# A change to a kernel

A Trainium2 kernel in raw Bass. Each change is traced through the code before it is run; then its result is given, and at the end why.

## The inputs

From the reference program:

~~~python
kernel_name = 'mk_decoder_preln_d2_seqx_r4_38a69a'
~~~

The reference program's inputs, by name, type and shape:

~~~text
x: float32 [8, 256, 256]
ctx_768: float32 [8, 256, 192]
L0_attn_Wq: float32 [4, 256, 256]
L0_attn_bq: float32 [4, 256]
L0_attn_Wk: float32 [4, 256, 256]
L0_attn_bk: float32 [4, 256]
L0_attn_Wv: float32 [4, 256, 256]
L0_attn_bv: float32 [4, 256]
L0_attn_Wo: float32 [4, 256, 256]
L0_attn_bo: float32 [4, 256]
L0_attn_W1: float32 [4, 256, 1024]
L0_attn_b1: float32 [4, 1024]
L0_attn_W2: float32 [4, 1024, 256]
L0_attn_b2: float32 [4, 256]
L0_attn_g1: float32 [4, 256]
L0_attn_be1: float32 [4, 256]
L0_attn_g2: float32 [4, 256]
L0_attn_be2: float32 [4, 256]
L0_attn_gf: float32 [256]
L0_attn_bef: float32 [256]
L0_xattn_Wv: float32 [128, 256]
L0_xattn_bv: float32 [128]
L0_xattn_Wt: float32 [128, 192]
L0_xattn_bt: float32 [128]
L0_ffn_gate_w: float32 [256, 8]
L0_ffn_w0: float32 [256, 256]
L0_ffn_b0: float32 [256]
L0_ffn_w1: float32 [256, 256]
L0_ffn_b1: float32 [256]
L1_attn_in_proj_w: float32 [1024, 256]
L1_attn_in_proj_b: float32 [1024]
L1_attn_conv_w: float32 [512, 1, 4]
L1_attn_conv_b: float32 [512]
L1_attn_x_proj_w: float32 [96, 512]
L1_attn_dt_proj_w: float32 [512, 64]
L1_attn_dt_proj_b: float32 [512]
L1_attn_out_proj_w: float32 [256, 512]
L1_attn_out_proj_b: float32 [256]
L1_attn_A_log: float32 [512, 16]
L1_attn_D: float32 [512]
L1_xattn_Wq: float32 [256, 512]
L1_xattn_Wk: float32 [192, 512]
L1_xattn_Wv: float32 [192, 512]
L1_xattn_Wo: float32 [512, 256]
L1_xattn_bo: float32 [256]
L1_ffn_Wr: float32 [256, 8]
L1_ffn_br: float32 [8]
L1_ffn_W1: float32 [8, 256, 1024]
L1_ffn_b1: float32 [8, 1024]
L1_ffn_W2: float32 [8, 1024, 256]
L1_ffn_b2: float32 [8, 256]
~~~

## The kernel

This version passes the check below. Parts that the changes do not touch are left out, as marked.

~~~python
import numpy as np
import concourse.bass as bass
from concourse import mybir
from contextlib import ExitStack
F32 = mybir.dt.float32
BF16 = mybir.dt.bfloat16
I32 = mybir.dt.int32
I16 = mybir.dt.int16
ALU = mybir.AluOpType
ACT = mybir.ActivationFunctionType
AX = mybir.AxisListType.X
P = 128
B, S, D = 8, 256, 256
N = B * S
NT = N // P
KC = D // P
PAIRS = B // 2
TT = 4
# ... lines 19 to 25 left out
DI, NS, DTR, KCONV = 512, 16, 64, 4
# ... lines 27 to 33 left out
NE, EF, CAP = 8, 1024, N * 2 // 8
# ... lines 35 to 39 left out
SCALE = QD ** -0.5
ATTN_STEPS, FFN_STEPS = 9, 12
END_STEPS = 5
# ... lines 43 to 53 stand in the diff
    c[:, C_ID:C_ID + P] = np.eye(P)
    c[:, C_TRI:C_TRI + P] = i[None, :] >= i[:, None]
    c[:, C_STRICT:C_STRICT + P] = i[None, :] > i[:, None]
    c[:, C_ONES:C_ONES + P] = 1.0
    c[:, C_BD:C_BD + KC * P] = (i // HD)[:, None] == (np.arange(KC * P) // VA)[None, :]
    c[:, C_EVEN] = (i // HD) % 2 == 0
    c[:, C_MID] = DECAY_MID
# ... lines 61 to 66 stand in the diff
        self.eng, self.sem, self.base, self.n = eng, sem, 0, 0
    def loop(self, it, per):
        self.enter()
        self.per = per
        self.at(it * per)
    def enter(self):
        self.start = self.base + self.n
    def at(self, done):
        self.base, self.n = self.start + done, 0
    def end_loop(self, times):
        assert self.n == self.per, (self.n, self.per)
        self.base, self.n = self.start + times * self.per, 0
# ... lines 79 to 84 left out
    def after(self, ins):
        self.passed(self.mark(ins))
    def apart(self, ins):
        self.n += 1
        ins.then_inc(self.sem, 1)
        hold(self.eng, self.sem, self.base + self.n)
def hold(eng, sem, value):
    eng.wait_ge(sem, value)
    eng.sem_inc(HELD[0], 1)
# ... lines 94 to 108 left out
class Arena:
    def __init__(self, tile, at):
        self.tile, self.at, self.top = tile, at, at
    def __call__(self, *shape, rows=P):
        n = int(np.prod(shape))
        part = self.tile[0:rows, self.at:self.at + n]
        self.at += n
        if len(shape) == 2:
            part = part.rearrange("p (a b) -> p a b", a=shape[0])
        elif len(shape) == 3:
            part = part.rearrange("p (a b c) -> p a b c", a=shape[0], b=shape[1])
        return part
def decoder(nc, t, out):
    ctx = ExitStack()
    def sem(name):
        return ctx.enter_context(nc.semaphore(name))
    ts = bass.ts
    ARENA = 51 * 1024 + 576
    arena = ctx.enter_context(nc.sbuf_tensor("arena", [P, ARENA], F32))
    keep = Arena(arena, 0)
    xst = keep(NT, D)
    hst = keep(NT, D)
    const = keep(C_ALL)
    stats, mv, ve, rstd = keep(TT, 6), keep(TT, 2), keep(TT), keep(TT)
    lgall = keep(NT, 8)
    ident, tri = const[:, C_ID:C_ID + P], const[:, C_TRI:C_TRI + P]
    strict, ones = const[:, C_STRICT:C_STRICT + P], const[:, C_ONES:C_ONES + P]
    mhalf, slot0 = const[:, C_MHALF:C_MHALF + TT], const[:, C_SLOT:C_SLOT + 8]
# ... lines 137 to 180 left out
    lg, gmax, gsum, cmp8, cnt2, coef = a(TT, E0), a(TT), a(TT), a(TT, E0), a(2, TT), a(2, TT)
# ... lines 182 to 188 left out
    Bs, Cs = zip(*((a(NG, W), a(NG, W)) for _ in range(2)))
    units_at = a.at
    dA, uh = [a(NG, W) for _ in range(2)], [a(NG, W) for _ in range(2)]
    dA.append(a(NG, W))
    uh.append(xn.rearrange("p t d -> p (t d)").rearrange("p (n t) -> p n t", n=NG))
    def chunks_at(at):
        return arena[:, at:at + IC * W].rearrange("p (c t) -> p c t", c=IC)
    xpad = arena[:, units_at:units_at + IC * 2 * (S + KCONV - 1)].rearrange("p (c s t) -> p c s t", c=IC, s=2)
# ... lines 197 to 199 left out
    mx, nm, sm = a(4, 2), a(4, 2), a(TT, QH)
    pexp, pT = [a(2, S) for _ in range(2)], [a(4, P) for _ in range(2)]
# ... lines 202 to 210 stand in the diff
    weights_at = a.at
# ... lines 212 to 218 stand in the diff
    rows_back = nc.dram_tensor("rows_from_experts", (NE * CAP, D), F32, kind="Internal").ap()
    pa = [ctx.enter_context(nc.psum_tensor(f"pa{i}", [P, 512], F32)) for i in range(4)]
# ... lines 221 to 224 left out
    const_in, x_in = sem("const_in"), [sem(f"x_in{p}") for p in range(PAIRS)]
# ... lines 226 to 240 left out
    zero_ready, zeroed = sem("zero_ready"), sem("zeroed")
# ... lines 242 to 244 left out
    xn_ready, xc_ready, x_kept, xf_kept = sem("xn_ready"), sem("xc_ready"), sem("x_kept"), sem("xf_kept")
# ... lines 246 to 248 left out
        sem(n) for n in ("gate_done", "gl_ready", "ge_ready", "pair_done", "eb_ready", "sil_ready"))
    in_done, in_out, conv_ready, xs_ready, xp_done, xp_out = (
        sem(n) for n in ("in_done", "in_out", "conv_ready", "xs_ready", "xp_done", "xp_out"))
# ... lines 252 to 254 left out
        sem(n) for n in ("da_ready", "scan_done", "hc_ready", "ysum_done", "yg_ready", "proj_done"))
    qkv_done, qkv_out, s2_done, nm_ready, pexp_ready = (sem(n) for n in ("qkv_done", "qkv_out", "s2_done", "nm_ready", "pexp_ready"))
    pT_done, pT_out, av2_done, at2_ready, wo2_done = (sem(n) for n in ("pT_done", "pT_out", "av2_done", "at2_ready", "wo2_done"))
    route_done, wo2_out = sem("route_done"), sem("wo2_out")
# ... lines 259 to 262 left out
    soft_e_ready, soft_u_ready, abs_ready, relu_ready = sem("soft_e_ready"), sem("soft_u_ready"), sem("abs_ready"), sem("relu_ready")
    logits_ready, sel_ready, rank_done, lt_ready, gexp_ready, places_ready = (
# ... lines 265 to 271 stand in the diff
    W2_IN, CROSS_W_IN = 16 * 13, 16 * 6
    GROUPS = PAIRS + 4 * L * PAIRS + PAIRS
    TR2, XN = 8, 4
    def row(i, n):
        return vecs[:, i, :].unsqueeze(1).broadcast_to([P, n, D])
# ... lines 277 to 280 left out
    def _(sp):
        sp.dma_start(const, t["consts"]).then_inc(const_in, 16)
        for p in range(PAIRS):
            sp.dma_start(xst[:, TT * p:TT * p + TT, :],
                         t["x"][p * W:(p + 1) * W, :].rearrange("(t p) d -> p t d", p=P)).then_inc(x_in[p], 16)
        def layer_weights(l, first):
            def after(sem, per_pair):
                if not first:
                    sp.wait_ge(sem, l * PAIRS * per_pair)
# ... lines 290 to 296 left out
            sp.dma_start(vecs[:, V_BV:V_G1, :], t["rows"][l, V_BV:V_G1].partition_broadcast(P)).then_inc(bvo_in, 16)
# ... lines 298 to 300 left out
            sp.dma_start(vecs[:, V_G1:V_B2, :], t["rows"][l, V_G1:V_B2].partition_broadcast(P)).then_inc(ln1_in, 16)
# ... lines 302 to 306 left out
            if not first:
                sp.wait_ge(h_ready, 2 * PAIRS + 2 * l * PAIRS)
            sp.dma_start(vecs[:, V_B2:, :], t["rows"][l, V_B2:].partition_broadcast(P)).then_inc(ln2_in, 16)
        layer_weights(0, True)
        sp.wait_ge(zero_ready, 1)
        for q in range(4):
            sp.dma_start(rows_to.rearrange("(q p r) d -> q p (r d)", q=4, p=P)[q], zero).then_inc(zeroed, 16)
# ... lines 314 to 320 left out
        sp.dma_start(rows2, t["rows2"].partition_broadcast(P)).then_inc(w_in_2, 16)
# ... lines 322 to 332 left out
        def spread_rows(p, again):
# ... lines 334 to 339 left out
            for g in range(NS // NG):
# ... lines 341 to 345 left out
                for first, tile in ((0, Bs[g % 2]), (NS, Cs[g % 2])):
                    sp.dma_start(tile, bc_rows[first + g * NG:first + g * NG + NG, :].partition_broadcast(P)).then_inc(rows_in[g % 2], 16)
        context(0)
        spread_rows(0, False)
        for p in range(1, PAIRS):
# ... lines 351 to 376 stand in the diff
        sp.wait_ge(out_done, 16 * PAIRS)
    @block.gpsimd
    def _(pool):
        step = Steps(pool, pool_step)
        def deviations(n, c, k):
            hold(pool, var_ready, n)
# ... lines 383 to 385 left out
        hold(pool, const_in, 16)
# ... lines 387 to 389 left out
        nc.gpsimd.tensor_copy(hbuf, hst[:, 0:TT, :]).then_inc(hbuf_ready, 1)
# ... lines 391 to 395 left out
        def layer(n, attn, ffn, end=None):
# ... lines 397 to 399 left out
            if attn and ffn:
                hold(pool, h_ready, 2 * n + 2)
                hold(pool, tr_done, 6 * m + 2)
                nc.gpsimd.tensor_copy(hbuf, hst[:, ts(p, TT), :]).then_inc(hbuf_ready, 1)
# ... lines 404 to 409 left out
            if attn:
                hold(pool, bvo_in, 16 * la + 16)
                if ffn:
                    hold(pool, r1_ready, 2 * m + 2)
                nc.gpsimd.tensor_tensor(xb, hst[:, ts(p, TT), :], row(V_BO, TT), ALU.add).then_inc(xb_ready, 1)
            if ffn:
                hold(pool, ln2_in, 16 * lf + 16)
                for s in range(2):
                    hold(pool, y_ready, 2 * m + s + 1)
                    nc.gpsimd.tensor_tensor(two(yb, s), two(y, s), row(V_B2, 2), ALU.add).then_inc(yb_ready, 1)
                for s in range(2):
                    deviations(PAIRS + groups + 2 + s + 1, 2 * s, 2)
                if end is not None:
                    deviations(PAIRS + groups + 5, 0, TT)
        attention_and_ffn(pool, layer)
        step.at(L * PAIRS * 4 + PAIRS)
# ... lines 426 to 434 stand in the diff
                        half = slice(IC // 2, IC)
                        hold(pool, lost_ready, p + 1)
                        step.apart(nc.gpsimd.tensor_tensor(soft_e[:, half], soft_e[:, half], soft_r[:, half], ALU.mult))
                        nc.gpsimd.tensor_tensor(dt[:, half], dt[:, half], soft_e[:, half], ALU.add).then_inc(corrected, 1)
                        hold(pool, dt_ready, 2 * p + 2)
                        for one in dA:
                            nc.gpsimd.memset(one.rearrange("p n (s t) -> p (n s) t", s=2)[:, :, 0], 0.0).then_inc(starts_ready, 1)
                    deviations(GROUPS + groups + k + 1, 0, TT)
                hold(pool, xc_ready, p + 1)
                nc.gpsimd.tensor_copy(xst[:, ts(p, TT), :], xc).then_inc(x_kept, 1)
            if q is not None:
                deviations(GROUPS + groups + (5 if p is not None else 1), 0, TT)
# ... lines 447 to 472 stand in the diff
            m = n - 1
            def evacuate(k, dst, src):
                act.wait_ge(tr_done, 6 * n + k + 1)
                nc.scalar.copy(dst, src).then_inc(tr_out, 1)
            if attn:
                for k in range(KC):
                    evacuate(k, hT[:, k, :], pt[k][:, :])
                for j in range(2 * KC):
                    act.wait_ge(min_ready, 4 * n + j + 1)
                    nc.scalar.activation(expq[:, j, :], expq[:, j, :], ACT.Exp).then_inc(exp_ready, 1)
# ... lines 483 to 495 left out
            def weighed(tile):
                act.wait_ge(av_done, 4 * n + tile + 1)
                nc.scalar.copy(num[tile % 2], po[tile % 2][:, :].rearrange("p (b q) -> p b q", b=H // HB)).then_inc(num_out, 1)
            def attention_evacuated(s):
                evacuate(4 + s, attT[:, :, s * S:(s + 1) * S], pt[s][:, :].rearrange("p (k t) -> p k t", k=KC))
            if not ffn:
                act.wait_ge(zeroed, 16 * 4)
            if attn:
                weighed(0)
                weighed(1)
                act.wait_ge(numT_done, 4 * n + 1)
                weighed(2)
                act.wait_ge(numT_done, 4 * n + 2)
                weighed(3)
                attention_evacuated(0)
                attention_evacuated(1)
        attention_and_ffn(act, layer)
        a_ = nc.scalar.activation
        step = Steps(act, act_step)
# ... lines 515 to 520 stand in the diff
                    act.wait_ge(tr2_done, TR2 * p + k + s + 1)
                    nc.scalar.copy(xnT[:, :, s * S:(s + 1) * S], pt[s][:, :].rearrange("p (k t) -> p k t", k=KC)).then_inc(tr2_out, 1)
            def gated(c):
                act.wait_ge(in_done, 8 * p + IC + c + 1)
                a_(zs[:, c, :], gate_banks[c][:, :], ACT.Silu, bias=in_b[:, IC + c:IC + c + 1]).then_inc(in_out, 1)
# ... lines 526 to 546 left out
            def decay_value(i, stepped):
                step.passed(stepped)
                a_(past_start(dA[i % len(dA)]), past_start(steps16[i % 2]), ACT.Copy, scale=-1.0 / DECAY_STEPS, bias=DECAY_TOP).then_inc(da_ready, 1)
# ... lines 550 to 574 left out
            if p is not None:
                step.at(ACT_STEPS * p)
                for k, (i, full, square, norm, of) in enumerate(((1, tT, tsq, tn, pa[3][:, :]), (0, vT, vsq, vn, pa[2][:, 0:TT]))):
# ... lines 578 to 580 left out
                    a_(full, pa[i][:, :], ACT.Identity, bias=sim_b[:, i:i + 1]).then_inc(vt_ready, 1)
                    a_(square, pa[i][:, :], ACT.Square, bias=sim_b[:, i:i + 1]).then_inc(vt_ready, 1)
                    act.wait_ge(nrm_done, 2 * p + k + 1)
                    a_(norm, of, ACT.Sqrt).then_inc(nrm_ready, 1)
                input_transposed(2)
                act.wait_ge(gl_ready, p + 1)
                a_(lg, lg, ACT.Exp).then_inc(ge_ready, 1)
                for i in range(TT):
                    act.wait_ge(eb_ready, TT * p + i + 1)
                    a_(eb[:, i, :], eb[:, i, :], ACT.Silu).then_inc(sil_ready, 1)
                input_transposed(4)
                if q is not None:
                    act.wait_ge(xf_kept, q + 1)
# ... lines 594 to 597 left out
                for c in range(IC):
                    act.wait_ge(conv_ready, IC * p + c + 1)
                    a_(xs[:, c, :], xs[:, c, :], ACT.Silu).then_inc(xs_ready, 1)
# ... lines 601 to 607 left out
                for c in range(IC):
                    act.wait_ge(dtp_done, IC * p + c + 1)
                    a_(soft_e[:, c, :], pa[c][:, :], ACT.Abs, bias=dt_b[:, c:c + 1]).then_inc(abs_ready, 1)
                act.wait_ge(abs_ready, IC * p + IC)
                halves = [slice(0, IC // 2), slice(IC // 2, IC)]
                for half in halves:
                    a_(soft_e[:, half], soft_e[:, half], ACT.Exp, scale=-1.0).then_inc(soft_e_ready, 1)
                for k, half in enumerate(halves):
                    act.wait_ge(soft_u_ready, 2 * p + k + 1)
                    a_(soft_l[:, half], soft_d[:, half], ACT.Ln).then_inc(soft_ready, 1)
                stepped = decay_steps(0, decay_exp(0))
            for i in range(CROSS_SLOTS):
                if p is not None and i == UNITS + 2:
                    projected(0, 4)
                if p is not None and i < UNITS:
                    if i + 1 < UNITS:
                        exped = decay_exp(i + 1)
                    decay_value(i, stepped)
                    if i + 1 < UNITS:
# ... lines 627 to 632 stand in the diff
                projected(8, 12)
            if q is not None:
                for s in range(2):
# ... lines 636 to 643 stand in the diff
                    act.wait_ge(tr3_done, 4 * q + 2 * j + s + 1)
                    nc.scalar.copy(xgT[:, :, s * S:(s + 1) * S], pt[s][:, :].rearrange("p (k t) -> p k t", k=KC)).then_inc(tr3_out, 1)
                act.wait_ge(we_in[j], 64 * q + 64)
                for m in range(EF // P):
                    act.wait_ge(up3_done, 16 * q + 8 * j + m + 1)
                    a_(gTe[:, m, :], pa[m % 4][:, :], ACT.Gelu, bias=b1e[j][:, m:m + 1]).then_inc(gelu3_ready, 1)
    @block.vector
    def _(dve):
        step = Steps(dve, dve_step)
        v = nc.vector
        def normalise(n, c, src, dst):
            for i, one in enumerate(src):
                last = v.bn_stats(out=stats[:, c + i, :], in_=one)
# ... lines 657 to 668 left out
        def first_rows(p):
            step.at(p)
            at = [bass.ds(p * TT + i, 1) for i in range(TT)]
            normalise(p + 1, 0, [xst[:, j, :].rearrange("p a d -> p (a d)") for j in at],
                      [hst[:, j, :].rearrange("p a d -> p (a d)") for j in at]).then_inc(h_ready, 2)
# ... lines 674 to 681 left out
        def layer(n, attn, ffn, end=None):
# ... lines 683 to 692 left out
            def scaled(group, s, rows, dst, gamma):
                dve.wait_ge(rstd_ready, PAIRS + 4 * m + ended + group + 1)
# ... lines 695 to 698 left out
            if ffn:
                lf, pf = ffn
                dve.wait_ge(xb_ready, m + 1)
                dve.wait_ge(h_ready, 2 * PAIRS + 2 * m)
# ... lines 703 to 710 left out
                for s in range(2):
                    scaled(s, s, r1, y, V_G1)
                    v.tensor_tensor(two(y, s), two(y, s), row(V_BE1, 2), ALU.add).then_inc(y_ready, 1)
            if attn:
# ... lines 715 to 726 left out
                v.tensor_scalar(kE, kf, const[:, C_EVEN:C_EVEN + 1], None, ALU.mult).then_inc(keo_ready, 1)
                v.tensor_scalar(kO, kf, const[:, C_ODD:C_ODD + 1], None, ALU.mult).then_inc(keo_ready, 1)
# ... lines 729 to 740 left out
            def mask_scores(tile):
                if tile >= 2:
                    dve.wait_ge(av_done, 4 * n + tile - 1)
                for g in range(4):
                    i = 4 * tile + g
                    dve.wait_ge(sc_done, 16 * n + i + 1)
                    v.tensor_tensor(scm[:, i % 8, :, :], pa[g][:, :].rearrange("p (h q) -> p h q", h=4),
                                    tri.unsqueeze(1).broadcast_to([P, 4, P]), ALU.mult).then_inc(scm_ready, 1)
            def divide(tile):
# ... lines 750 to 753 left out
                v.tensor_tensor(att[:, tile, :].rearrange("p (h e) -> p h e", h=H), num[:, :, 0:HD],
                                den[:, tile, :].unsqueeze(2).broadcast_to([P, H, HD]), ALU.mult).then_inc(att_ready, 1)
# ... lines 756 to 761 left out
            def ffn_normalised(s):
                scaled(2 + s, s, r1, r1, V_G2)
                v.tensor_tensor(hst[:, bass.ds(pf * TT + 2 * s, 2), :], two(r1, s), row(V_BE2, 2), ALU.add).then_inc(h_ready, 1)
# ... lines 765 to 785 left out
            if end is not None:
                dve.wait_ge(w_in_2, W2_IN)
                hold(dve, h_ready, 2 * PAIRS + 2 * m + 2)
                rows_of = [hst[:, bass.ds(end * TT + i, 1), :].rearrange("p a d -> p (a d)") for i in range(TT)]
                pair = hst[:, ts(end, TT), :]
                step.after(normalise(PAIRS + 4 * m + ended + 5, 0, rows_of, rows_of))
                for gain, op in ((r_gf, ALU.mult), (r_bef, ALU.add)):
                    step.after(v.tensor_tensor(pair, pair, gain.unsqueeze(1).broadcast_to([P, TT, D]), op))
                step.after(v.tensor_tensor(xst[:, ts(end, TT), :], xst[:, ts(end, TT), :], pair, ALU.add))
            assert step.n == (ATTN_STEPS if attn else 0) + (FFN_STEPS if ffn else 0) + (END_STEPS if end is not None else 0)
        attention_and_ffn(dve, layer)
        step.at(L * PAIRS * (ATTN_STEPS + FFN_STEPS) + PAIRS * END_STEPS)
        dve.wait_ge(w_in_2, W2_IN)
        dve.wait_ge(a_exp, 1)
        dve.wait_ge(h_ready, LAYERS_DONE)
# ... lines 801 to 806 stand in the diff
            def wide(r, n):
                return r.unsqueeze(1).broadcast_to([P, n, r.shape[1]])
# ... lines 809 to 811 left out
            def cross(i):
                if i % 2 == 0 and i // 2 < 16:
                    u = i // 2
                    dve.wait_ge(s2_done, 16 * q + u + 1)
                    step.after(v.tensor_reduce(mx[:, u % 4, :], bank_score[:, :].rearrange("p (b j) -> p b j", b=2), AX, ALU.max))
                    v.tensor_scalar(nm[:, u % 4, :], mx[:, u % 4, :], -SCALE, None, ALU.mult).then_inc(nm_ready, 1)
                if i % 8 == 0 and i >= 8:
# ... lines 819 to 821 left out
                    v.tensor_tensor(at2.rearrange("p (h d) -> p h d", h=QH), bank_av[:, :].rearrange("p (h d) -> p h d", h=QH),
                                    sm[:, tile, :].unsqueeze(2).broadcast_to([P, QH, QD]), ALU.mult).then_inc(at2_ready, 1)
# ... lines 824 to 830 left out
            def drive(i):
# ... lines 832 to 836 left out
                v.tensor_tensor(uh[i % len(uh)], dtx[:, c, :].unsqueeze(1).broadcast_to([P, NG, W]), Bs[g % 2], ALU.mult).then_inc(u_ready, 1)
            def unit(i):
# ... lines 839 to 843 left out
                v.tensor_tensor_scan(h.rearrange(flat), decay.rearrange(flat), h.rearrange(flat), 0.0, ALU.mult, ALU.add).then_inc(scan_done, 1)
# ... lines 845 to 849 left out
                v.tensor_tensor(h, h, Cs[g % 2], ALU.mult).then_inc(hc_ready, 1)
            if p is not None:
# ... lines 852 to 872 left out
                v.tensor_tensor(lg, gates, gmax.unsqueeze(2).broadcast_to([P, TT, E0]), ALU.subtract).then_inc(gl_ready, 1)
# ... lines 874 to 893 left out
                if q is not None:
                    dve.wait_ge(xf_kept, q + 1)
                step.after(v.memset(xpad[:, :, :, 0:3], 0.0))
                for c in range(IC):
                    dve.wait_ge(in_out, 8 * p + c + 1)
                    dst = xs[:, c, :].rearrange("p (s t) -> p s t", s=2)
                    for tap in range(KCONV):
                        at = KCONV - 1 - tap
# ... lines 902 to 929 left out
                for k, half in enumerate(halves):
                    dve.wait_ge(soft_ready, 2 * p + k + 1)
                    step.after(v.scalar_tensor_tensor(soft_l[:, half], soft_d[:, half], 1.0, soft_l[:, half], ALU.is_gt, ALU.mult))
# ... lines 933 to 936 left out
                    v.tensor_tensor(dtx[:, half], dt[:, half], xs[:, half], ALU.mult).then_inc(dtx_ready, 1)
# ... lines 938 to 941 left out
            for i in range(UNITS):
                if p is not None:
# ... lines 944 to 949 stand in the diff
                for c in range(IC):
                    dve.wait_ge(ysum_done, UNITS * p + UNITS - IC + c + 1)
                    step.after(v.scalar_tensor_tensor(dtx[:, c, :], xs[:, c, :], skip[:, c:c + 1], pa[c][:, :], ALU.mult, ALU.add))
                    v.tensor_tensor(dtx[:, c, :], dtx[:, c, :], zs[:, c, :], ALU.mult).then_inc(yg_ready, 1)
            if q is not None:
                cross(UNITS)
            if p is not None:
# ... lines 957 to 959 left out
                v.tensor_tensor(xc, xc, wide(r_out, TT), ALU.add).then_inc(xc_ready, 1)
                dve.wait_ge(xc_ready, p + 1)
                normalised(4)
            if q is not None:
                cross(UNITS + 3)
                dve.wait_ge(wo2_out, 4 * q + 4)
                rows_of = [xst[:, bass.ds(q * TT + i, 1), :].rearrange("p a d -> p (a d)") for i in range(TT)]
                step.apart(v.tensor_tensor(xst[:, ts(q, TT), :], xst[:, ts(q, TT), :], wide(r_xo, TT), ALU.add))
                normalise(groups + (5 if p is not None else 1), 0, rows_of, [xr[:, i, :] for i in range(TT)]).then_inc(xr_ready, 1)
# ... lines 969 to 1014 stand in the diff
                if not first:
                    dve.wait_ge(ye_kept[j], 16 * q)
                for s in range(2):
                    dve.wait_ge(down3_done[j], 2 * q + s + 1)
                    v.tensor_tensor(two(ye[j], s), po[s][:, :].rearrange("p (t d) -> p t d", t=2),
                                    b2e[j].unsqueeze(1).broadcast_to([P, 2, D]), ALU.add).then_inc(ye_ready[j], 1)
        experts_out(0, True)
        with dve.Fori(1, NE // 2) as q:
            experts_out(q, False)
# ... lines 1024 to 1032 stand in the diff
        def transposed(dst, src):
            return nc.tensor.transpose(dst, src, ident)
        pe.wait_ge(const_in, 16)
        def layer(n, attn, ffn, end=None):
            m = n - 1
            def scores(tile):
                for e in range(4):
                    for g in range(4):
# ... lines 1041 to 1044 left out
                        last = mm(pa[g][:, ts(e, P)], keys, qf[ts(g, 32), c, ts(tile, P)], start=True, stop=True)
# ... lines 1046 to 1085 left out
            def up(half):
# ... lines 1087 to 1167 left out
            if attn:
# ... lines 1169 to 1178 left out
                project(0)
                weighed_transposed(3)
                attention_transposed(1)
# ... lines 1182 to 1187 stand in the diff
                for s in range(2):
                    if k:
                        pe.wait_ge(tr2_out, TR2 * p + k + s - 1)
# ... lines 1191 to 1195 left out
            def state_sum(i):
                g, c = i // IC, i % IC
                pe.wait_ge(hc_ready, UNITS * p + i + 1)
                for n in range(NG):
                    last = mm(pa[c][:, :], ident, uh[i % len(uh)][:, n, :], start=g == 0 and n == 0, stop=g == NS // NG - 1 and n == NG - 1)
# ... lines 1201 to 1271 left out
            if p is not None:
# ... lines 1273 to 1276 left out
                mm(pa[1][:, :], w_st[0:CT - P, 1, :], ctxT[0:CT - P, 1, :], start=False, stop=True).then_inc(vt_done, 1)
                pe.wait_ge(vt_ready, 4 * p + 2)
                mm(pa[3][:, :], ones, tsq, start=True, stop=True).then_inc(nrm_done, 1)
# ... lines 1280 to 1301 left out
                for m in range(2 * IC):
# ... lines 1303 to 1310 left out
                    for c in ((0,), (1,), (2, 3), ())[m - IC] if m >= IC else ():
# ... lines 1312 to 1317 left out
                        to_bc = mm(pt[1][0:BC, :], w_xp[:, c, DTR:], xs[:, c, :], start=c == 0, stop=c == IC - 1)
# ... lines 1319 to 1322 left out
                for c in range(IC):
                    mm(pa[c][:, :], w_dt[:, ts(c, P)], dtr, start=True, stop=True).then_inc(dtp_done, 1)
                pe.wait_ge(soft_e_ready, 2 * p + 2)
                pe.wait_ge(relu_ready, IC * p + IC)
            for i in range(UNITS + 1):
                if q is not None:
                    cross_scores(i)
                if p is not None and i:
# ... lines 1331 to 1336 stand in the diff
                pe.wait_ge(yg_ready, IC * p + IC)
                for s in range(2):
                    for i in range(2):
                        for c in range(IC):
                            last = mm(pa[s][:, ts(i, D)], dtx[:, c, ts(2 * s + i, P)], w_out[:, c, :], start=c == 0, stop=c == IC - 1)
# ... lines 1342 to 1353 left out
            if q is not None:
# ... lines 1355 to 1363 left out
                for i in range(TT):
                    for c in range(KC):
                        last = mm(po[0][:, ts(i, NE)], xrT[:, c, ts(i, P)], w_r[:, c, :], start=c == 0, stop=c == KC - 1)
                last.then_inc(route_done, 1)
# ... lines 1368 to 1377 stand in the diff
                for s in range(2):
                    if j:
                        pe.wait_ge(tr3_out, 4 * q + s + 1)
                    for c in range(KC):
                        for i in range(2):
                            last = transposed(pt[s][:, ts(2 * c + i, P)], xg[j][:, 2 * s + i, ts(c, P)])
                    last.then_inc(tr3_done, 1)
                pe.wait_ge(we_in[j], 64 * q + 64)
# ... lines 1386 to 1392 left out
                if j or not first:
                    pe.wait_ge(ye_ready[1 - j], 2 * q + 2 * j)
# ... lines 1395 to 1405 left out
def host_arrays(inputs):
    f = {k: np.asarray(a) for k, a in inputs.items()}
    c = np.ascontiguousarray
    rows = [f["L0_attn_" + n] for n in ("bv", "bo", "g1", "be1", "b2", "g2", "be2")]
# ... lines 1410 to 1450 left out
~~~

## The check

Each version is built for the chip and then run in the instruction-level simulator with its race detector on. The run must end, and the outputs must be finite and agree with the reference within bounds. A version can fail by a data race, a semaphore race, a deadlock, NaN or inf, wrong values, a read of memory that it has not written, or a refusal by the build. The simulator fills memory that was never written with NaN and refuses most reads of bytes that still belong to an earlier tile.

## Change 1, to the kernel above

~~~diff
--- before.py
+++ after.py
@@ -43,11 +43,13 @@
 SSM_STEPS, CROSS_STEPS = 55, 22
 ACT_STEPS = 2 * UNITS
 CROSS_SLOTS = 36
+ROUTED_EARLY = 43
 C_ID, C_TRI, C_STRICT, C_ONES, C_BD = 0, 128, 256, 384, 512
 C_EVEN = C_BD + KC * P
 C_ODD, C_MHALF, C_SLOT = C_EVEN + 1, C_EVEN + 2, C_EVEN + 6
 C_MID = C_SLOT + 8
-C_ALL = C_MID + 1
+C_LOWER = C_MID + 1
+C_ALL = C_LOWER + NE * NE
 def shape_constants():
     c = np.zeros((P, C_ALL), np.float32)
     i = np.arange(P)
@@ -61,6 +63,8 @@
     c[:, C_ODD] = (i // HD) % 2 == 1
     c[:, C_MHALF:C_MHALF + 4] = -0.5
     c[:, C_SLOT:C_SLOT + 8] = 512.0 * np.arange(8)
+    e = np.arange(NE)
+    c[:, C_LOWER:C_ALL] = (e[None, :] < e[:, None]).reshape(1, -1)
     return c
 class Steps:
     def __init__(self, eng, sem):
@@ -202,9 +206,11 @@
     at2, at2T = a(QI), a(QC, P)
     assert a.at <= EARLY, (a.at, EARLY)
     a = Arena(arena, STAGE)
-    cmp3, cnt, sel, top = a(NT, NE), a(NT, NE), a(NT, NE), [a(NT, NE) for _ in range(2)]
+    above, level = a(NT, NE, NE), a(NT, NE, NE)
+    cnt, sel, top = a(NT, NE), a(NT, NE), [a(NT, NE) for _ in range(2)]
     picked, before, rank = a(NT, NE), a(NT, NE), a(NT, NE)
     lt, gate, rk, base, over, place = ([a(NT) for _ in range(2)] for _ in range(6))
+    order, part, share = ([a(NT) for _ in range(2)] for _ in range(3))
     gexp = a(NT)
     into = [a(NT).bitcast(I32) for _ in range(2)]
     outof = [a(NT).bitcast(I32) for _ in range(2)]
@@ -212,7 +218,7 @@
     w1e, w2e = [a(KC, EF) for _ in range(2)], [a(EF // P, D) for _ in range(2)]
     b1e, b2e = [a(EF // P) for _ in range(2)], [a(D) for _ in range(2)]
     xg, xgT, gTe, ye = [a(TT, D) for _ in range(2)], a(KC, W), a(EF // P, W), [a(TT, D) for _ in range(2)]
-    back = arena[:, weights_at:weights_at + 2 * NT * D].rearrange("p (i d) -> p i d", d=D)
+    back = [a(NT, D) for _ in range(2)]
     assert a.at <= ARENA, a.at
     rows_to = nc.dram_tensor("rows_to_experts", (NE * CAP, D), F32, kind="Internal").ap()
     bc_rows = nc.dram_tensor("bc_rows", (BC, W), F32, kind="Internal").ap()
@@ -265,7 +271,8 @@
         sem(n) for n in ("logits_ready", "sel_ready", "rank_done", "lt_ready", "gexp_ready", "places_ready"))
     scattered, tr3_done, tr3_out, up3_done, gelu3_ready = (sem(n) for n in ("scattered", "tr3_done", "tr3_out", "up3_done", "gelu3_ready"))
     we_in, xg_in, down3_done, ye_ready, ye_kept = ([sem(f"{n}{j}") for j in range(2)] for n in ("we_in", "xg_in", "down3_done", "ye_ready", "ye_kept"))
-    back_in, final_ready = [sem(f"back_in{p}") for p in range(PAIRS)], sem("final_ready")
+    back_in = [[sem(f"back_in{k}_{p}") for p in range(PAIRS)] for k in range(2)]
+    order_ready, final_ready = sem("order_ready"), sem("final_ready")
     HELD[0] = sem("held")
     V_BV, V_BO, V_G1, V_BE1, V_B2, V_G2, V_BE2 = range(7)
     LAYERS_DONE = 2 * PAIRS * (L + 1)
@@ -351,26 +358,28 @@
             sp.wait_ge(qkv_done, 12 * p - 4)
             context(p)
             spread_rows(p, True)
-        sp.wait_ge(logits_ready, PAIRS)
-        for first in (True, False):
-            if first:
-                loads = ExitStack()
-                q = 0
-            else:
-                loads = sp.Fori(1, NE // 2)
-            with loads as at:
-                q = 0 if first else at
-                for j in range(2):
-                    if not first:
-                        sp.wait_ge(ye_ready[j], 2 * q)
-                    e = 2 * q + j
-                    sp.dma_start(w1e[j], t["L1_ffn_W1"][e].rearrange("(k p) n -> p k n", p=P)).then_inc(we_in[j], 16)
-                    sp.dma_start(b1e[j], t["b1e_cols"][e]).then_inc(we_in[j], 16)
-                    sp.dma_start(w2e[j], t["L1_ffn_W2"][e].rearrange("(m p) n -> p m n", p=P)).then_inc(we_in[j], 16)
-                    sp.dma_start(b2e[j], t["L1_ffn_b2"][e].partition_broadcast(P)).then_inc(we_in[j], 16)
-                    if first and j == 0:
-                        sp.wait_ge(scattered, 16 * 2 * NT)
-                    sp.dma_start(xg[j], rows_to[ts(e, CAP), :].rearrange("(t p) d -> p t d", p=P)).then_inc(xg_in[j], 16)
+        def expert_weights(e, j):
+            sp.dma_start(w1e[j], t["L1_ffn_W1"][e].rearrange("(k p) n -> p k n", p=P)).then_inc(we_in[j], 16)
+            sp.dma_start(b1e[j], t["b1e_cols"][e]).then_inc(we_in[j], 16)
+            sp.dma_start(w2e[j], t["L1_ffn_W2"][e].rearrange("(m p) n -> p m n", p=P)).then_inc(we_in[j], 16)
+            sp.dma_start(b2e[j], t["L1_ffn_b2"][e].partition_broadcast(P)).then_inc(we_in[j], 16)
+        def expert_rows(e, j):
+            sp.dma_start(xg[j], rows_to[ts(e, CAP), :].rearrange("(t p) d -> p t d", p=P)).then_inc(xg_in[j], 16)
+        def keep_rows(e, j):
+            sp.wait_ge(ye_ready[j], 2 * (e // 2) + 2)
+            sp.dma_start(rows_back[ts(e, CAP), :].rearrange("(t p) d -> p t d", p=P), ye[j]).then_inc(ye_kept[j], 16)
+        sp.wait_ge(xc_ready, PAIRS)
+        for j in range(2):
+            expert_weights(j, j)
+        sp.wait_ge(scattered, 16 * 2 * NT)
+        for j in range(2):
+            expert_rows(j, j)
+        for e in range(2, NE):
+            keep_rows(e - 2, e % 2)
+            expert_weights(e, e % 2)
+            expert_rows(e, e % 2)
+        for e in range(NE - 2, NE):
+            keep_rows(e, e % 2)
         for p in range(PAIRS):
             sp.wait_ge(final_ready, TT * p + TT)
             sp.dma_start(out[p * W:(p + 1) * W, :].rearrange("(t p) d -> p t d", p=P), xst[:, TT * p:TT * p + TT, :]).then_inc(out_done, 16)
@@ -426,9 +435,20 @@
         pool.sem_inc(x_kept, 1)
         pool.sem_inc(xf_kept, 1)
         step.enter()
+        def send_rows(first, end, places):
+            pool.wait_ge(zeroed, 16 * 4)
+            pool.wait_ge(places_ready, places)
+            pool.wait_ge(xf_kept, end // TT + 1)
+            for i in range(first, end):
+                for k in range(2):
+                    nc.gpsimd.indirect_dma_start(
+                        out=rows_to, out_offset=bass.IndirectOffsetOnAxis(ap=into[k][:, i:i + 1], axis=0), in_=hst[:, i, :], in_offset=None,
+                        bounds_check=NE * CAP - 1, oob_is_err=False).then_inc(scattered, 16)
         def mixer(p, q):
             groups = 0 if q is None else 5 * q + 4
             step.at(groups if q is None else groups + q + 1)
+            if p is None:
+                send_rows(0, NT - TT, 1)
             if p is not None:
                 for k in range(4):
                     if k == 3:
@@ -447,26 +467,17 @@
                 hold(pool, xr_ready, q + 1)
                 nc.gpsimd.tensor_copy(hst[:, ts(q, TT), :], xr).then_inc(xf_kept, 1)
         ssm_and_cross(pool, mixer)
-        pool.wait_ge(zeroed, 16 * 4)
-        pool.wait_ge(places_ready, 1)
-        pool.wait_ge(xf_kept, PAIRS + 1)
-        for i in range(NT):
-            for k in range(2):
+        send_rows(NT - TT, NT, 2)
+        for k in range(2):
+            for j in range(2):
+                pool.wait_ge(ye_kept[j], 16 * (NE // 2 - 1 + (1 - j if k == 0 else 1)))
+            pool.wait_ge(order_ready, 2)
+            rows = CAP * (NE - 1 + k)
+            for i in range(NT):
                 nc.gpsimd.indirect_dma_start(
-                    out=rows_to, out_offset=bass.IndirectOffsetOnAxis(ap=into[k][:, i:i + 1], axis=0), in_=hst[:, i, :], in_offset=None,
-                    bounds_check=NE * CAP - 1, oob_is_err=False).then_inc(scattered, 16)
-        with pool.Fori(0, NE // 2) as q:
-            for j in range(2):
-                hold(pool, ye_ready[j], 2 * q + 2)
-                nc.gpsimd.dma_start(rows_back[ts(2 * q + j, CAP), :].rearrange("(t p) d -> p t d", p=P), ye[j]).then_inc(ye_kept[j], 16)
-        for j in range(2):
-            pool.wait_ge(ye_kept[j], 16 * (NE // 2))
-        for i in range(NT):
-            for k in range(2):
-                nc.gpsimd.indirect_dma_start(
-                    out=back[:, 2 * i + k, :], out_offset=None, in_=rows_back,
+                    out=back[k][:, i, :], out_offset=None, in_=rows_back[0:rows, :],
                     in_offset=bass.IndirectOffsetOnAxis(ap=outof[k][:, i:i + 1], axis=0),
-                    bounds_check=NE * CAP - 1, oob_is_err=False).then_inc(back_in[i // TT], 16)
+                    bounds_check=rows - 1, oob_is_err=False).then_inc(back_in[k][i // TT], 16)
     @block.scalar
     def _(act):
         def layer(n, attn, ffn, end=None):
@@ -515,6 +526,9 @@
         act.wait_ge(w_in_2, W2_IN)
         a_(acol, acol, ACT.Exp).then_inc(a_exp, 1)
         step.enter()
+        def top_gates(first, end, ready):
+            act.wait_ge(lt_ready, ready)
+            a_(gexp[:, first:end], gexp[:, first:end], ACT.Exp).then_inc(gexp_ready, 1)
         def mixer(p, q):
             def input_transposed(k):
                 for s in range(2):
@@ -627,6 +641,8 @@
                         stepped = decay_steps(i + 1, exped)
                 if q is not None:
                     cross(i)
+                if p is None and i == 8:
+                    top_gates(0, NT - TT, 1)
             if p is not None:
                 projected(4, 8)
                 input_transposed(6)
@@ -636,8 +652,7 @@
                     act.wait_ge(xrT_done, 2 * q + s + 1)
                     nc.scalar.copy(xrT[:, :, s * S:(s + 1) * S], pt[s][:, :].rearrange("p (k t) -> p k t", k=KC)).then_inc(xrT_out, 1)
         ssm_and_cross(act, mixer)
-        act.wait_ge(lt_ready, 1)
-        a_(gexp, gexp, ACT.Exp).then_inc(gexp_ready, 1)
+        top_gates(NT - TT, NT, 2)
         with act.Fori(0, NE // 2) as q:
             for j in range(2):
                 for s in range(2):
@@ -801,6 +816,80 @@
         v.tensor_scalar(acol, acol, -1.0, None, ALU.mult).then_inc(a_ready, 1)
         dve.wait_ge(a_ready, 1)
         step.enter()
+        def compared(first, end):
+            n = end - first
+            lg = lgall[:, first:end, :]
+            one, other = lg.unsqueeze(2).broadcast_to([P, n, NE, NE]), lg.unsqueeze(3).broadcast_to([P, n, NE, NE])
+            mask = const[:, C_LOWER:C_LOWER + NE * NE].rearrange("p (e f) -> p e f", e=NE).unsqueeze(1).broadcast_to([P, n, NE, NE])
+            up, tie = above[:, first:end], level[:, first:end]
+            v.tensor_tensor(up, one, other, ALU.is_gt)
+            step.after(v.tensor_tensor(tie, one, other, ALU.is_equal))
+            step.after(v.tensor_tensor(tie, tie, mask, ALU.mult))
+            step.after(v.tensor_tensor(up, up, tie, ALU.add))
+            step.after(v.tensor_reduce(cnt[:, first:end, :], up, AX, ALU.add))
+            v.tensor_scalar(sel[:, first:end, :], cnt[:, first:end, :], 2.0, None, ALU.is_lt).then_inc(sel_ready, 1)
+        def chosen(first, end):
+            at = slice(first, end)
+            for k in range(2):
+                last = v.tensor_scalar(top[k][:, at], cnt[:, at], float(k), None, ALU.is_equal)
+            step.after(last)
+            for k in range(2):
+                step.after(v.tensor_tensor(picked[:, at], top[k][:, at], lgall[:, at], ALU.mult))
+                step.after(v.tensor_reduce(lt[k][:, at], picked[:, at], AX, ALU.add))
+            v.tensor_tensor(gexp[:, at], lt[1][:, at], lt[0][:, at], ALU.subtract).then_inc(lt_ready, 1)
+            slots = slot0.unsqueeze(1).broadcast_to([P, end - first, NE])
+            for k in range(2):
+                step.after(v.tensor_tensor(picked[:, at], top[k][:, at], slots, ALU.mult))
+                step.after(v.tensor_reduce(base[k][:, at], picked[:, at], AX, ALU.add))
+        def ranked(first, end, ready):
+            dve.wait_ge(rank_done, ready)
+            total = pa[1][:, 0:NT * NE].rearrange("p (t e) -> p t e", t=NT)
+            if first == 0:
+                step.after(v.memset(before[:, 0, :], 0.0))
+            for i in range(max(first, 1), end):
+                step.after(v.tensor_tensor(before[:, i, :], total[:, i - 1, :], before[:, i - 1, :], ALU.add))
+            at = slice(first, end)
+            step.after(v.tensor_tensor(rank[:, at], pa[0][:, 0:NT * NE].rearrange("p (t e) -> p t e", t=NT)[:, at], before[:, at], ALU.add))
+        def placed(first, end):
+            at = slice(first, end)
+            for k in range(2):
+                step.after(v.tensor_tensor(picked[:, at], top[k][:, at], rank[:, at], ALU.mult))
+                step.after(v.tensor_reduce(rk[k][:, at], picked[:, at], AX, ALU.add))
+                step.after(v.tensor_scalar(over[k][:, at], rk[k][:, at], float(CAP), float(NE * CAP), ALU.is_ge, ALU.mult))
+                step.after(v.tensor_tensor(over[k][:, at], over[k][:, at], rk[k][:, at], ALU.add))
+                last = v.tensor_tensor(into[k][:, at], over[k][:, at], base[k][:, at], ALU.add)
+                if k:
+                    last.then_inc(places_ready, 1)
+        def weighed(first, end, ready):
+            at = slice(first, end)
+            dve.wait_ge(gexp_ready, ready)
+            step.after(v.tensor_scalar(gate[0][:, at], gexp[:, at], 1.0, None, ALU.add))
+            step.after(v.reciprocal(gate[0][:, at], gate[0][:, at]))
+            step.after(v.tensor_tensor(gate[1][:, at], gate[0][:, at], gexp[:, at], ALU.mult))
+            for k in range(2):
+                v.scalar_tensor_tensor(gate[k][:, at], rk[k][:, at], float(CAP), gate[k][:, at], ALU.is_lt, ALU.mult)
+                last = v.scalar_tensor_tensor(place[k][:, at], rk[k][:, at], CAP - 1.0, base[k][:, at], ALU.min, ALU.add)
+            step.after(last)
+            v.tensor_tensor(outof[0][:, at], place[0][:, at], place[1][:, at], ALU.min)
+            v.tensor_tensor(outof[1][:, at], place[0][:, at], place[1][:, at], ALU.max).then_inc(order_ready, 1)
+            v.tensor_tensor(order[0][:, at], place[0][:, at], place[1][:, at], ALU.is_lt)
+            step.after(v.tensor_tensor(order[1][:, at], place[0][:, at], place[1][:, at], ALU.is_gt))
+            for k in range(2):
+                v.tensor_tensor(part[0][:, at], order[k][:, at], gate[0][:, at], ALU.mult)
+                step.after(v.tensor_tensor(part[1][:, at], order[1 - k][:, at], gate[1][:, at], ALU.mult))
+                step.after(v.tensor_tensor(share[k][:, at], part[0][:, at], part[1][:, at], ALU.add))
+        def early_routing(i):
+            if i == 1:
+                dve.wait_ge(logits_ready, PAIRS - 1)
+                compared(0, NT - TT)
+            if i == 3:
+                chosen(0, NT - TT)
+            if i == 5:
+                ranked(0, NT - TT, 1)
+            if i == 7:
+                placed(0, NT - TT)
+            if i == 9:
+                weighed(0, NT - TT, 1)
         def mixer(p, q):
             step.at((SSM_STEPS * p if p is not None else SSM_STEPS * PAIRS) + (CROSS_STEPS * q if q is not None else 0))
             xct, xnt = [xc[:, i, :] for i in range(TT)], [xn[:, i, :] for i in range(TT)]
@@ -944,6 +1033,7 @@
                     unit(i)
                 elif i:
                     cross(i - 1)
+                    early_routing(i - 1)
             if q is not None:
                 cross(UNITS - 1)
             if p is not None:
@@ -969,46 +1059,15 @@
                 dve.wait_ge(route_done, q + 1)
                 v.tensor_tensor(lgall[:, ts(q, TT), :], po[0][:, 0:TT * NE].rearrange("p (t e) -> p t e", t=TT), wide(r_r, TT), ALU.add)\
                     .then_inc(logits_ready, 1)
-            assert step.n == (SSM_STEPS if p is not None else 0) + (CROSS_STEPS if q is not None else 0), step.n
+            assert step.n == (SSM_STEPS if p is not None else ROUTED_EARLY) + (CROSS_STEPS if q is not None else 0), step.n
         ssm_and_cross(dve, mixer)
-        step.at(PAIRS * (SSM_STEPS + CROSS_STEPS))
-        def each(row):
-            return row.unsqueeze(2).broadcast_to([P, NT, NE])
+        step.at(PAIRS * (SSM_STEPS + CROSS_STEPS) + ROUTED_EARLY)
         dve.wait_ge(logits_ready, PAIRS)
-        for e in range(NE):
-            if e:
-                v.tensor_tensor(cmp3[:, :, 0:e], lgall[:, :, 0:e], lgall[:, :, e:e + 1].broadcast_to([P, NT, e]), ALU.is_ge)
-            step.after(v.tensor_tensor(cmp3[:, :, e:NE], lgall[:, :, e:NE], lgall[:, :, e:e + 1].broadcast_to([P, NT, NE - e]), ALU.is_gt))
-            step.after(v.tensor_reduce(cnt[:, :, e], cmp3, AX, ALU.add))
-        v.tensor_scalar(sel, cnt, 2.0, None, ALU.is_lt).then_inc(sel_ready, 1)
-        for k in range(2):
-            last = v.tensor_scalar(top[k], cnt, float(k), None, ALU.is_equal)
-        step.after(last)
-        for k in range(2):
-            step.after(v.tensor_tensor(picked, top[k], lgall, ALU.mult))
-            step.after(v.tensor_reduce(lt[k], picked, AX, ALU.add))
-        v.tensor_tensor(gexp, lt[1], lt[0], ALU.subtract).then_inc(lt_ready, 1)
-        dve.wait_ge(rank_done, 1)
-        total = pa[1][:, 0:NT * NE].rearrange("p (t e) -> p t e", t=NT)
-        step.after(v.memset(before[:, 0, :], 0.0))
-        for i in range(1, NT):
-            step.after(v.tensor_tensor(before[:, i, :], total[:, i - 1, :], before[:, i - 1, :], ALU.add))
-        step.after(v.tensor_tensor(rank, pa[0][:, 0:NT * NE].rearrange("p (t e) -> p t e", t=NT), before, ALU.add))
-        dve.wait_ge(gexp_ready, 1)
-        step.after(v.tensor_scalar(gate[0], gexp, 1.0, None, ALU.add))
-        step.after(v.reciprocal(gate[0], gate[0]))
-        step.after(v.tensor_tensor(gate[1], gate[0], gexp, ALU.mult))
-        for k in range(2):
-            step.after(v.tensor_tensor(picked, top[k], rank, ALU.mult))
-            step.after(v.tensor_reduce(rk[k], picked, AX, ALU.add))
-            step.after(v.tensor_tensor(picked, top[k], slot0.unsqueeze(1).broadcast_to([P, NT, NE]), ALU.mult))
-            step.after(v.tensor_reduce(base[k], picked, AX, ALU.add))
-            step.after(v.tensor_scalar(over[k], rk[k], float(CAP), float(NE * CAP), ALU.is_ge, ALU.mult))
-            step.after(v.tensor_tensor(over[k], over[k], rk[k], ALU.add))
-            step.after(v.tensor_tensor(into[k], over[k], base[k], ALU.add))
-            step.after(v.scalar_tensor_tensor(gate[k], rk[k], float(CAP), gate[k], ALU.is_lt, ALU.mult))
-            step.after(v.scalar_tensor_tensor(outof[k], rk[k], CAP - 1.0, base[k], ALU.min, ALU.add))
-        v.memset(picked, 0.0).then_inc(places_ready, 1)
+        compared(NT - TT, NT)
+        chosen(NT - TT, NT)
+        ranked(NT - TT, NT, 2)
+        placed(NT - TT, NT)
+        weighed(NT - TT, NT, 2)
         def experts_out(q, first):
             for j in range(2):
                 dve.wait_ge(we_in[j], 64 * q + 64)
@@ -1024,9 +1083,13 @@
         dve.wait_ge(x_kept, PAIRS + 1)
         for i in range(NT):
             if i % TT == 0:
-                dve.wait_ge(back_in[i // TT], 16 * 2 * TT)
-            step.after(v.scalar_tensor_tensor(xst[:, i, :], back[:, 2 * i, :], gate[0][:, i:i + 1], xst[:, i, :], ALU.mult, ALU.add))
-            v.scalar_tensor_tensor(xst[:, i, :], back[:, 2 * i + 1, :], gate[1][:, i:i + 1], xst[:, i, :], ALU.mult, ALU.add).then_inc(final_ready, 1)
+                dve.wait_ge(back_in[0][i // TT], 16 * TT)
+            last = v.scalar_tensor_tensor(xst[:, i, :], back[0][:, i, :], share[0][:, i:i + 1], xst[:, i, :], ALU.mult, ALU.add)
+        step.after(last)
+        for i in range(NT):
+            if i % TT == 0:
+                dve.wait_ge(back_in[1][i // TT], 16 * TT)
+            v.scalar_tensor_tensor(xst[:, i, :], back[1][:, i, :], share[1][:, i:i + 1], xst[:, i, :], ALU.mult, ALU.add).then_inc(final_ready, 1)
     @block.tensor
     def _(pe):
         mm = nc.tensor.matmul
@@ -1182,6 +1245,12 @@
                 project(1)
         attention_and_ffn(pe, layer)
         pe.wait_ge(w_in_2, W2_IN)
+        flat_sel = sel.rearrange("p t e -> p (t e)")
+        def ranks(first, end, ready):
+            pe.wait_ge(sel_ready, ready)
+            at = slice(first * NE, end * NE)
+            mm(pa[0][:, at], strict, flat_sel[:, at], start=True, stop=True)
+            mm(pa[1][:, at], ones, flat_sel[:, at], start=True, stop=True).then_inc(rank_done, 1)
         def mixer(p, q):
             def input_transposed(k, n):
                 pe.wait_ge(xn_ready, XN * p + n)
@@ -1331,6 +1400,8 @@
                     state_sum(i - 1)
                 if q is not None:
                     cross(i)
+                if p is None and i == 5:
+                    ranks(0, NT - TT, 1)
             if p is not None:
                 pe.wait_ge(w_cross_in, CROSS_W_IN)
                 projections(0, 2)
@@ -1368,10 +1439,7 @@
             if p is not None:
                 pe.wait_ge(qkv_out, 12 * p + 12)
         ssm_and_cross(pe, mixer)
-        pe.wait_ge(sel_ready, 1)
-        flat_sel = sel.rearrange("p t e -> p (t e)")
-        mm(pa[0][:, 0:NT * NE], strict, flat_sel, start=True, stop=True)
-        mm(pa[1][:, 0:NT * NE], ones, flat_sel, start=True, stop=True).then_inc(rank_done, 1)
+        ranks(NT - TT, NT, 2)
         def experts(q, first):
             for j in range(2):
                 pe.wait_ge(xg_in[j], 16 * q + 16)
~~~

### Trace

1. Hunks in order.
 - Constants: `ROUTED_EARLY = 43`, and `C_LOWER` adds 64 columns to `const`.
 - `shape_constants` fills an 8x8 mask.
 - Arena: `above, level` replace `cmp3`, `order, part, share` are new, and `back` gets its own space.
 - Semaphores: `back_in` becomes 2 x PAIRS, and `order_ready` is new.
 - SP: the expert loop is unrolled, the first weights go after `xc_ready`, and the `rows_back` stores move here from Pool.
 - Pool: `send_rows` in two parts (tiles 0-11 and 12-15), gathers in two passes.
 - ACT: `top_gates` in two parts, the first at slot 8.
 - DVE: routing in two parts, at slots 1, 3, 5, 7, 9 of the last mixer and after it; final sum in two passes.
 - PE: `ranks` in two parts on `pa[0]`, `pa[1]`, the first at slot 5.

2. Does `ROUTED_EARLY` match the marks? `compared`: tie, tie*mask, up+tie, reduce = 4. `chosen`: 1 + 4 + 4 = 9, running 13. `ranked(0, 12)`: memset 1, tiles 1..11 = 11, rank 1, so 13, running 26. `placed`: 4 per k = 8, running 34. `weighed`: 3 + 1 + 1 + 2*2 = 9, total 43. The assert becomes 43 + 22 with `p is None`, and `step.at(4*(55+22) + 43)` agrees with it.

3. Is the new comparison legal and right? `one` has free steps (8, 0, 1), `other` (8, 1, 0), the mask (0, 8, 1): three free dimensions each. The Trainium skill, on DVE scalar operands, gives this layout as three 3-D patterns, and its SBUF page counts partitions separately from the step/count pairs. All are SBUF fp32 starting at partition 0. Value: `up[e,f] = lg[f] > lg[e]`, tie counted where f < e. The old code used `is_ge` for columns below e and `is_gt` above, the same rule. `up` is issued without a mark, but two marked DVE instructions follow before `up` is read, and DVE is an in-order queue with each `step.after` waiting for a later completion.

4. Are the logits of tiles 0-11 there? The wait is `logits_ready >= PAIRS - 1` = 3, the increments of q = 0, 1, 2, covering tiles 0-11. The fourth comes at the end of this same mixer on DVE itself, after `early_routing`, so no other increment can meet the wait. The second half waits for 4.

5. Can the slots deadlock? DVE slot 1 gives `sel_ready` 1. PE at i = 5 waits for it, then gives `rank_done` 1. DVE at slot 5 waits for that, having already issued `cross(0..5)`. DVE slot 3 gives `lt_ready` 1, ACT after `cross(8)` waits for it, and DVE slot 9 waits for `gexp_ready` 1 after its own `cross(9)`. Every printed edge goes back to an equal or lower slot. Pool blocks at `send_rows(0, 12, 1)` until DVE slot 7; its next duty is `deviations` after the cross slots, so no engine needs it earlier. The bodies of the PE and ACT `cross` are left out.

6. PSUM: do ranks in `pa[0]`, `pa[1]` meet other traffic at slot 5? In a mixer with both p and q, `state_sum` accumulates in `pa[c]` for all four banks while cross runs, so cross lives in other banks on what is printed. PE ended p = 3 with `pe.wait_ge(qkv_out, 12 * p + 12)`, so the projections have been evacuated. The second call writes columns 96-127 with start=True. The Trainium skill's PSUM page says that clears bits and not data, so `total[:, 11]` at columns 88-95 of `pa[1]` keeps its value for tile 12. DVE reads of these banks ended at slot 5, before `sel_ready` 2, so PE and DVE do not collide. `experts` writes `pa` only after `xg_in`, which follows `scattered`, `places_ready` 2 and the DVE reads.

7. `chosen`, `placed`, `weighed`: is any producer read before it lands? `lt` and `base` reductions are marked. `into[0]` is unmarked, but four marked operations follow before the `places_ready` increment on `into[1]`. `place[0]` and `gate[0]` precede the marked `place[1]`. `part` is rewritten for k = 1 after the marked `share[0]`. `order[0]` precedes the marked `order[1]`. All named tiles are written before being read, per column slice.

8. Scatter. `send_rows(0, 12, 1)` waits `xf_kept >= 12//4 + 1 = 4`: the initial increment plus q = 0, 1, 2. Pool later copies `xr` into tiles 12-15 of `hst`, disjoint from the DMAs' sources. The second call waits for 5 and `places_ready` 2. Total increments are 24 + 8 = 32 DMAs, and SP waits 16*2*16 = 512.

9. SP expert loop. e = 2: `keep_rows(0, 0)` waits `ye_ready[0] >= 2`, after which weights and rows for expert 2 overwrite slot 0. `ye_ready` follows the down matmuls, thus gelu, up matmuls, transposes and both biases. e = 7: waits `ye_ready[1] >= 6`. Last: `keep_rows(7, 1)` waits 8. DVE writes `ye[j]` again only after `ye_kept[j] >= 16*q`. Experts 0 and 1 both load before any wait on `ye_ready`, so the chain starts.

10. Gathers. For k = 0 the waits are `ye_kept[0] >= 64` and `ye_kept[1] >= 48`: experts 0, 2, 4, 6 and 1, 3, 5. Could the store of expert 7 fill the 48 early? The DMA page warns of two DMAs sharing a semaphore. Here the last `ye[1]` is written after `ye_kept[1] >= 48`, and SP issues the store after that, so no. Indices are the smaller place, at most expert 6, hence below 3584 = 512*7. The store of expert 7 writes rows 3584 up, outside `rows_back[0:3584]`. For k = 1 both waits are 64.

11. Final sum. `share[0]` takes gate 0 where place 0 is smaller, otherwise gate 1, matching `outof[0]` as minimum; `share[1]` is the converse. Dropped choices have gate zero and read a kept row. The two places cannot be equal, being in different experts. Each `back_in[k][pair]` gets 4 DMAs, 64 = 16*TT. The second pass reads `xst` after `step.after(last)`.

12. Space and overlay. The stage region now holds 3312 floats of routing and 26128 of experts and `back`: 29440 against `ARENA` 52800, so it fits if STAGE is at most 23360. STAGE and EARLY stand in left-out lines. The keep tiles printed end near 9.2k. Do the routing tiles or early weights cover live cross buffers (`pexp`, `pT`, `at2`), or `xc`, `xnT` read just after `xc_ready`? This needs the left-out addresses and cannot be settled. `back` no longer covers the weights, which its overlap with expert 7 requires.

13. Weighing. Every count, wait and value traced closes. The riskiest printed access is the gather beside the last expert's store, closed by `rows = CAP * (NE - 1 + k)` with the `ye_kept` waits. The remaining exposure is the overlay of early weights and routing tiles on last-pair buffers, a possible race, or a failed assert on space. The forecast is that the version passes, with that reservation.

Verdict before the run: it passes the check (chance of passing: 66 in 100).

### Result

The version passed the check. It also gave the right result on a Trainium2 chip.

## Why change 1 passed

A near version failed with a data race:

~~~text
RaceCondition: Single-core race (core 0)
READ(arena) without proper synchronization with prior op WRITE(arena) which is DVE instruction #2624, but this READ is only synchronized with DVE instructions through #2623.
Prior Instruction I-5789 : DVE TensorTensor wait:S[route_done]>=4 out=[dt.float32@arena_set+9175:[[52800, 128], [1, 32]]] in=[dt.float32@po0_set:[[512, 128], [1, 32]], dt.float32@arena_set+52728:[[52800, 128], [0, 4], [1, 8]]] op=AluOpType.add  update:S[logits_ready]++1
[cut]
~~~

From that version to this one:

~~~diff
--- before.py
+++ after.py
@@ -881,4 +881,5 @@
         def early_routing(i):
             if i == 1:
+                dve.wait_ge(logits_ready, PAIRS - 1)
                 compared(0, NT - TT)
             if i == 3:
@@ -1062,4 +1063,5 @@
         ssm_and_cross(dve, mixer)
         step.at(PAIRS * (SSM_STEPS + CROSS_STEPS) + ROUTED_EARLY)
+        dve.wait_ge(logits_ready, PAIRS)
         compared(NT - TT, NT)
         chosen(NT - TT, NT)
~~~

The easiest break is DVE reading its own logits. The last mixer ends with `v.tensor_tensor(lgall[:, ts(q, TT), :], ...)`, which only increments `logits_ready`, and `compared(NT - TT, NT)` reads those bytes almost at once. The near version had no `dve.wait_ge(logits_ready, PAIRS)` there.

Its message fits: the prior write waits `S[route_done]>=4` and writes 32 floats at `arena_set+9175`. With `C_ALL` 847, `lgall` starts at 9079, and tile 12 is 96 floats on, at 9175. The reader was synchronised through DVE #2623, one short of #2624. The message cuts off the reader. It is likely the first comparison of `compared(NT - TT, NT)`, the `is_gt` into `up`.

The deciding rule is in the Trainium skill's VectorE page as well as the message: program order on DVE does not make a read after write safe without a semaphore. `step.at` only resets Python counts and emits no wait. The kernel before the change had the same wait before its single routing pass; here it stays in front of the second half.

The early half has its own `dve.wait_ge(logits_ready, PAIRS - 1)`. Whether dropping that one alone would fail is not run; the message names only the fourth write.

The trace in hindsight. The forecast was right. Step 4 decided it: it found both waits, 3 for tiles 0-11 and 4 for the rest, though it checked them as counts and did not say that DVE needs the second against its own write. Recounted: 43 marks, 3312 and 26128 floats, 512 for `scattered`, 48 and 64 for `ye_kept`. Steps 5 and 12 rested on left-out lines: the `cross` bodies and the addresses of STAGE and EARLY. The pass settles, for the build and the simulated run, the space assert, the slot order and the overlay of early weights and routing tiles on last-pair buffers; the chip run gave the right result.

To carry over. When a DVE stage is split and moved next to the DVE instruction that writes its input, check that each part waits on that write's own semaphore at its full count or on a later marked DVE instruction, or has an explicit drain in between. Queue order and a step counter that merely resets its base do not cover it.
